# A change to a kernel

A Trainium2 kernel in raw Bass. Each change is traced through the code before it is run; then its result is given, and at the end why.

## The inputs

From the reference program:

~~~python
kernel_name = 'mk_gps_d1_gnn_r8_1a441d'
~~~

The reference program's inputs, by name, type and shape:

~~~text
x: float32 [6250, 256]
src: int32 [100000]
dst: int32 [100000]
L0_gnn_weight: float32 [256, 256]
L0_gnn_attn_l: float32 [4, 64]
L0_gnn_attn_r: float32 [4, 64]
L0_mix_w_qkv: float32 [1536, 256]
L0_mix_w_out: float32 [256, 512]
L0_mix_b_out: float32 [256]
L0_ffn_router_w1: float32 [256, 128]
L0_ffn_router_b1: float32 [128]
L0_ffn_router_w2: float32 [128, 6]
L0_ffn_router_b2: float32 [6]
L0_ffn_expert_w1: float32 [6, 256, 256]
L0_ffn_expert_b1: float32 [6, 256]
L0_ffn_expert_w2: float32 [6, 256, 256]
L0_ffn_expert_b2: float32 [6, 256]
L0_ffn_expert_w3: float32 [6, 256, 256]
L0_ffn_expert_b3: float32 [6, 256]
~~~

## The kernel

This version passes the check below. Parts that the changes do not touch are left out, as marked.

~~~python
import concourse.bass as bass
from concourse import mybir
from contextlib import ExitStack
FP32 = mybir.dt.float32
FP32R = mybir.dt.float32r
I32 = mybir.dt.int32
ALU = mybir.AluOpType
ACT = mybir.ActivationFunctionType
AX = mybir.AxisListType
N, D = 6250, 256
GH, GC = 4, 64
MH, MC = 8, 64
MI = MH * MC
E, F, RH = 6, 256, 128
EPS = 1e-5
P = 125
T = N // P
KC = D // 128
CH = 5
CHUNKS = T // CH
XB = 4
PR = T // 2
KB, VB, LAG = 4, 3, 3
XTW = D + GH
GW = D + 2 * GH
SQ = MC + 1
Q = 10
SIZES = (4, 5, 5, 4, 4, 3)
ENDS = tuple(sum(SIZES[:g + 1]) for g in range(len(SIZES)))
GROUPS = len(SIZES)
RB = 4
SLOTS = 5
S = 128
HB = 2
REG = N + S
EP = 8
NT = (N + E * (S - 1)) // S
PAIRS = NT // HB
U = 7
U1 = 5
EL = 3
ROW = D + 6
C_NMR, C_R, C_W, C_TOK, C_POS = D, D + 1, D + 2, D + 4, D + 5
ROW1 = D + ROW
SKIP = 1 << 20
LW = KC * F
EW = 3 * LW
ROUNDS = 3 * E
AL_STEPS, R_STEPS = 6, 20
ROUTE_STEPS = (0, 1, 9, 14)
ROUTE = {end - 1: g for g, end in enumerate(ENDS)}
STATS_AT = {c: max(0, -(-(CH * c - 7) // 2)) for c in range(2, CHUNKS)}
PREP_EPS, PREP_BO, PREP_W = 1, 15, 20
POOL_C = 14
def group_of(i):
    return next(g for g in range(GROUPS) if i < ENDS[g])
def tiles_of(g):
    return range(2 * (ENDS[g] - SIZES[g]), 2 * ENDS[g])
def gps_layer(nc, x, src, dst, w_kv, w_q, w_oT, b_out, w_g, a_l, a_r, rw1, rb1, rw2, rb2,
              ew1, eb1, ew2, eb2, ew3, eb3, out):
    ctx = ExitStack()
    with ctx:
        def sb(name, shape, dt=FP32):
            return ctx.enter_context(nc.sbuf_tensor(name, shape, dt))
        def sem(name):
            return ctx.enter_context(nc.semaphore(name))
        def placed(name, shape, dt=FP32):
            at = -(-nc.sbuf_base // 32) * 32
            return sb(name, shape, dt), at
        def over(name, shape, at, dt=FP32):
            return nc.alloc_sbuf_tensor_at(name, shape, dt, offset=at)[:, :]
        xt_tab = nc.dram_tensor("xt_tab", (N, XTW), FP32, kind="Internal").ap()
        al_tab = nc.dram_tensor("al_tab", (N, GH), FP32, kind="Internal").ap()
        tab0 = nc.dram_tensor("tab0", (E * REG + S, ROW), FP32, kind="Internal").ap()
        tab1 = nc.dram_tensor("tab1", (E * REG + S, ROW1), FP32, kind="Internal").ap()
        wt_h = nc.dram_tensor("wt_h", (E, 128, EW), FP32, kind="Internal").ap()
        wt_l = nc.dram_tensor("wt_l", (E, 128, EW), FP32, kind="Internal").ap()
# ... lines 78 to 93 left out
        skip_rows = sb("skip_rows", [128, ROW1])
# ... lines 95 to 97 left out
        work = sb("work", [128, 6 * MI])
# ... lines 99 to 156 left out
        NTT = NT
        NM = -(-N // S)
# ... lines 159 to 170 left out
        tab_row = sb("tab_row", [1, 2, NTT], I32)
        tab_e = sb("tab_e", [1, 2, NTT], I32)
        fill = sb("fill", [1, 2, EP], I32)
        rb = [(arena, weight_in)[u >= U1][:, at:at + HB * ROW1].rearrange("p (b n) -> p b n", b=HB)
              for u in range(U) for at in (u % U1 * HB * ROW1,)]
        WT = HB * KC * S
        xe = staged[:, 0:2 * HB * D].rearrange("p (a b n) -> p a b n", a=2, b=HB)
        def halves(rows, at):
            return rows[:, at:at + WT].rearrange("p (b c n) -> p b c n", b=HB, c=KC)
        def rows_of(rows, at):
            return rows[:, at:at + HB * F].rearrange("p (b n) -> p b n", b=HB)
        hs1, hs2 = rows_of(work, 0), rows_of(work, HB * F)
        b3w = [rows_of(work, HB * F * (2 + b)) for b in range(2)]
        b3_sb = xring[:, 0:E * D]
# ... lines 185 to 187 left out
        in_h, h1_h, h2_h = [halves(now_h, WT * i) for i in range(3)]
        in_l, h1_l, h2_l = [halves(now_l, WT * i) for i in range(3)]
        be = [over(f"be{q}", [128, E * F], at) for q, at in enumerate((wkv_h_at, wkv_l_at))]
        kv_ps = [ctx.enter_context(nc.psum_tensor(f"kv_ps{b}", [128, 2 * MI], FP32)) for b in range(2)]
        pt = [ctx.enter_context(nc.psum_tensor(f"pt{b}", [128, 512], FP32)) for b in range(2)]
        xt_ps = ctx.enter_context(nc.psum_tensor("xt_ps", [128, 512], FP32))
        d_ps = ctx.enter_context(nc.psum_tensor("d_ps", [128, 512], FP32))
        def quad(bank):
            return bank[:, 0:WT].rearrange("p (b c n) -> p b c n", b=HB, c=KC)
        def two_rows(bank):
            return bank[:, 0:HB * F].rearrange("p (b n) -> p b n", b=HB)
# ... lines 199 to 204 left out
        tin_ps, th1_ps, th2_ps = quad(pt[0]), quad(pt[1]), quad(xt_ps)
        l1_ps, l2_ps = two_rows(banks[0]), two_rows(banks[1])
        l3_ps = [two_rows(banks[2 + b]) for b in range(2)]
# ... lines 208 to 236 left out
        cnt_done, tstep, tab_done, fill_out = sem("cnt_done"), sem("tstep"), sem("tab_done"), [sem(f"fill_out{k}") for k in range(2)]
        fill_ready = sem("fill_ready")
        r_in = [sem(f"r_in{u}") for u in range(U)]
        xe_done, tin_done, in_h_done, in_l_done = sem("xe_done"), sem("tin_done"), sem("in_h_done"), sem("in_l_done")
        l1_done, hs1_done, th1_done = sem("l1_done"), sem("hs1_done"), sem("th1_done")
        h1_h_done, h1_l_done = sem("h1_h_done"), sem("h1_l_done")
        l2_done, hs2_done, th2_done = sem("l2_done"), sem("hs2_done"), sem("th2_done")
        h2_h_done, h2_l_done = sem("h2_h_done"), sem("h2_l_done")
        l3_done, y_done, b3w_ready, b3w_done = sem("l3_done"), sem("y_done"), sem("b3w_ready"), sem("b3w_done")
        z_out = [sem(f"z_out{u}") for u in range(U)]
# ... lines 247 to 250 left out
        STORE = 16 * 3
        WIDE = (slice(0, 112), slice(112, P))
        def loaded(c):
            return x_in[c % XB], 32 * (c // XB + 1)
        def cv_tile(r):
            return 2 + 5 * r // 2
        def scattered(g):
            return 16 * sum(2 * SIZES[a] for a in range(g % RB, g + 1, RB))
        def experts(engine, regs, k, j):
            part = regs[(j // EL) % 2]
            engine.load(part, tab_e[0:1, k, j * HB:(j + EL) * HB])
            return [engine.snap(reg, min_val=0, max_val=E - 1) for reg in part]
        def expert_regs(engine, name):
            return [[engine.alloc_register(f"{name}{h}_{i}") for i in range(EL * HB)] for h in range(2)]
        def tiles(engine, k, regs, step):
            es = {}
            for j in range(-1, PAIRS + 2):
                if has(j) and j % EL == 0:
                    for i, e in enumerate(experts(engine, regs, k, j)):
                        es[j + i // HB, i % HB] = e
                step(j, es)
        def turn(n):
            return n // U
        def uses(u, n):
            return (n - u + U - 1) // U
        def has(j):
            return 0 <= j < PAIRS
        block = ctx.enter_context(nc.Block())
        @block.sync
        def _(sp):
            def chunks(w):
                return w.rearrange("(c p) n -> p c n", p=128)
            def wide(to, frm, signal):
                for part in WIDE:
                    sp.dma_start(to[part], frm[part]).then_inc(signal, 16)
            def put(r):
                e, at = r // 3, (r % 3) * LW
                for tab, half in ((wt_h, cv_h[r % 2].bitcast(FP32)), (wt_l, cv_l[r % 2])):
                    sp.dma_start(tab[e, :, at:at + LW], half).then_inc(cv_out[r % 2], 16)
            def take(r):
                sp.dma_start(cv_raw[r % 2].rearrange("p (c n) -> p c n", c=KC),
                             (ew1, ew2, ew3)[r % 3][r // 3].rearrange("(c p) n -> p c n", p=128)).then_inc(raw_in[r % 2], 16)
            def load_x(c):
                wide(xc[c % XB], x_t[:, c * CH:(c + 1) * CH, :], x_in[c % XB])
# ... lines 295 to 331 left out
            def load_x2(i):
                wide(x2in[:, i % SLOTS, :, :], x_t[:, 2 * i:2 * i + 2, :], x2_in[i % SLOTS])
# ... lines 334 to 337 left out
            for layer, b in enumerate((eb1, eb2)):
                sp.dma_start(be[layer], b.rearrange("e n -> (e n)").partition_broadcast(128)).then_inc(be_in, 16)
            for b in range(2):
                sp.wait_ge(cv_out[b], 16 * ROUNDS)
            for i in range(PR):
# ... lines 343 to 345 left out
                if i % 3 == 2 and i // 3 < E:
                    e = i // 3
                    sp.wait_ge(ma_done, i + 1)
                    for new, tab in ((we_h, wt_h), (we_l, wt_l)):
                        sp.dma_start(new[:, e * EW:(e + 1) * EW].bitcast(FP32), tab[e]).then_inc(we_in, 16)
            sp.wait_ge(y2_done, PR)
            sp.dma_start(b3_sb, eb3.rearrange("e n -> (e n)").partition_broadcast(128)).then_inc(b3_in, 16)
            sp.wait_ge(pool_c, POOL_C)
            for k in range(2):
                tab = (tab0, tab1)[k]
                sp.dma_start(tab[E * REG:E * REG + S, :], skip_rows[:, ROW1 - tab.shape[1]:ROW1]).then_inc(fill_out[k], 16)
            sp.wait_ge(fill_ready, 1)
            end_regs = [sp.alloc_register(f"end{e}") for e in range(E)]
            def fill_up(k):
                tab = (tab0, tab1)[k]
                rows = skip_rows[:, ROW1 - tab.shape[1]:ROW1]
                sp.load(end_regs, fill[0:1, k, 0:E])
                for reg in end_regs:
                    end = sp.snap(reg, min_val=0, max_val=(E - 1) * REG + N)
                    sp.dma_start(tab[bass.ds(end, S), :], rows).then_inc(fill_out[k], 16)
            fill_up(0)
            sp.wait_ge(tab_done, 1)
            sp.wait_ge(fill_out[0], 16 * (E + 1))
            for g in range(GROUPS - RB, GROUPS):
                sp.wait_ge(sc_out[g % RB], scattered(g))
            def load(k, j):
                tab = (tab0, tab1)[k]
                n = k * PAIRS + j
                for h in range(HB):
                    first = sp.value_load(tab_row[0:1, k, j * HB + h:j * HB + h + 1], min_val=0, max_val=E * REG)
                    if h == 0 and turn(n) > 0:
                        sp.wait_ge(z_out[n % U], turn(n) * 16 * HB)
                    sp.dma_start(rb[n % U][:, h, ROW1 - tab.shape[1]:ROW1], tab[bass.ds(first, S), :]).then_inc(r_in[n % U], 16)
            for k in range(2):
                if k == 1:
                    sp.wait_ge(tab_done, 2)
                    for u in range(U):
                        sp.wait_ge(z_out[u], 16 * HB * uses(u, PAIRS))
                    sp.wait_ge(fill_out[1], 16 * (E + 1))
                for j in range(PAIRS):
                    load(k, j)
                    if k == 0 and j == U - 1:
                        fill_up(1)
            for u in range(U):
                sp.wait_ge(z_out[u], 16 * HB * uses(u, 2 * PAIRS))
        @block.gpsimd
        def _(pool):
# ... lines 393 to 396 left out
            for old in (x_h, x_l):
                pool.memset(old[:, :, :, P:128].bitcast(FP32), 0.0).then_inc(pool_c, 1)
            def normal(t):
                c = t // CH
                if t % CH == 0:
                    pool.wait_ge(fin_done, 2 * c + 2)
                if t >= 4:
                    pool.wait_ge(pt_ready, t - 3)
                at = c % 2 * CH + t % CH
                pool.tensor_scalar(xn[:, t % 4, :], xc[c % XB][:, t % CH, :], rs[:, at:at + 1], nmr[:, at:at + 1],
                                   ALU.mult, ALU.add).then_inc(xn_ready, 1)
            def kv_lower(part):
                half, c = part // 2, part % 2
                cols = slice(half * MI, half * MI + MI)
                pool.wait_ge(kv_hd, half + 1)
                pool.tensor_tensor(wkv_l[:, c, cols], kv_raw[:, c, cols], wkv_h[:, c, cols].bitcast(FP32),
                                   ALU.subtract).then_inc(kv_ld, 1)
            for t in range(T):
                normal(t)
# ... lines 416 to 444 left out
            pool.iota(jj[:, :], pattern=[[1, NTT]], base=0, channel_multiplier=0,
                      allow_small_or_imprecise_dtypes=True).then_inc(pool_c, 1)
            pool.memset(skip_rows[:, 0:D + C_TOK], 0.0).then_inc(pool_c, 1)
            pool.iota(skip_rows[:, D + C_TOK:ROW1].bitcast(I32), pattern=[[0, 2]], base=SKIP,
                      channel_multiplier=0).then_inc(pool_c, 1)
            for g in range(GROUPS):
                pool.wait_ge(row_ready, g + 1)
                for j in range(2 * SIZES[g]):
                    pool.indirect_dma_start(out=tab0, out_offset=bass.IndirectOffsetOnAxis(ap=pos0[:, g % RB, j:j + 1], axis=0),
                                            in_=xr[g % RB][:, j, :], in_offset=None).then_inc(sc_out[g % RB], 16)
            for k in range(2):
                def third_bias(j):
                    n = k * PAIRS + j
                    for h in range(HB):
                        row = rb[n % U][:, h, :]
                        pool.wait_ge(b3w_ready, n * HB + h + 1)
                        pool.tensor_tensor(row[:, 0:D], b3w[n % 2][:, h, :], row[:, D:2 * D] if k == 0 else row[:, 0:D],
                                           ALU.add).then_inc(b3w_done, 1)
                def scatter(j):
                    u = (k * PAIRS + j) % U
                    for h in range(HB):
                        pool.wait_ge(y_done, (k * PAIRS + j) * HB + h + 1)
                        if k == 0:
                            pool.indirect_dma_start(
                                out=tab1, out_offset=bass.IndirectOffsetOnAxis(
                                    ap=rb[u][:, h, D + C_POS:D + C_POS + 1].bitcast(I32), axis=0),
                                in_=rb[u][:, h, :], in_offset=None, bounds_check=E * REG - 1, oob_is_err=False
                            ).then_inc(z_out[u], 16)
                        else:
                            pool.indirect_dma_start(
                                out=out, out_offset=bass.IndirectOffsetOnAxis(
                                    ap=rb[u][:, h, D + C_TOK:D + C_TOK + 1].bitcast(I32), axis=0),
                                in_=rb[u][:, h, 0:D], in_offset=None, bounds_check=N - 1, oob_is_err=False
                            ).then_inc(z_out[u], 16)
                for j in range(PAIRS + 2):
                    if has(j):
                        third_bias(j)
                    if has(j - 2):
                        scatter(j - 2)
        @block.scalar
        def _(act):
            def stdev(c):
                part = slice(c % 2 * CH, c % 2 * CH + CH)
                act.wait_ge(ag_done, (c + 1) * CH)
                act.activation(sd[:, part], mv[:, part, 1], ACT.Sqrt, bias=eps_sb[0:P, 0:1]).then_inc(sd_done, 1)
            def upper(i):
                act.wait_ge(pt_ready, 2 * i + 2)
                act.activation(x_h[:, 2 * i:2 * i + 2, :, 0:P], quad(pt[i % 2])[:, :, :, 0:P], ACT.Copy).then_inc(xh_ready, 1)
            def table(t):
                act.wait_ge(xt_ready, t + 1)
                if t % CH == 0 and t >= 2 * CH:
                    act.wait_ge(xt_out[t // CH % 2], STORE * (t // CH // 2))
                act.activation(xts[:, t % (2 * CH), :], banks[t % 4][0:P, 0:GW], ACT.Copy).then_inc(xts_done, 1)
            act.wait_ge(prep, PREP_EPS)
            stdev(0)
            act.wait_ge(wg_c, 1)
            act.activation(wg_h[:, :, :], wg_raw, ACT.Copy).then_inc(wg_hd, 1)
            upper(0)
            stdev(1)
# ... lines 504 to 521 left out
            def exps():
                act.activation(al[:, 2, :, :], al[:, 1, :, :], ACT.Exp).then_inc(ex_done, 1)
# ... lines 524 to 553 left out
            def step(i):
                if 0 <= i - 2 < PR:
                    act.wait_ge(rh_done, i - 1)
                    act.activation(rhT[:, :], rh_ps[:, 0:2 * P], ACT.Relu, bias=rb1_sb[:, 0:1]).then_inc(rhT_done, 1)
                if i < PR:
                    part = slice(i % 2 * 2, i % 2 * 2 + 2)
                    act.wait_ge(ag2_done, 2 * i + 2)
                    act.activation(sd[:, part], mv[:, part, 1], ACT.Sqrt, bias=eps_sb[0:P, 0:1]).then_inc(sd2_done, 1)
                if 0 <= i - 1 < PR:
                    g, q = group_of(i - 1), (i - 1) % 2
                    act.wait_ge(fin2_done, 2 * i)
                    if i >= 3:
                        act.wait_ge(t2_done, i - 2)
                    for h in range(2):
                        row = xr[g % RB][:, 2 * (i - 1) + h - tiles_of(g)[0], :]
                        act.activation(xnr[:, q, h, :], row[:, 0:D], ACT.Identity, bias=row[:, C_NMR:C_NMR + 1],
                                       scale=row[:, C_R:C_R + 1]).then_inc(xn2_done, 1)
                    act.wait_ge(t2_done, i)
                    act.activation(xTr[:, :, :, 0:P], quad(pt[q])[:, :, :, 0:P], ACT.Copy).then_inc(xT2_done, 1)
                if i - 2 in ROUTE:
                    b = ROUTE[i - 2]
                    n = 2 * SIZES[b]
                    act.wait_ge(lgx_ready, b + 1)
                    act.activation(lg[:, 2, 0:n, :], lg[:, 1, 0:n, :], ACT.Exp).then_inc(ex2_done, 1)
                if i - 4 in ROUTE:
                    b = ROUTE[i - 4]
                    n = 2 * SIZES[b]
                    act.wait_ge(d_ready, b + 1)
                    act.activation(tw[:, 5, 0:n], tw[:, 4, 0:n], ACT.Exp).then_inc(ex3_done, 1)
            for i in range(PR + 6):
                step(i)
            act.wait_ge(tab_done, 2)
            act_e = expert_regs(act, "act_e")
            act.wait_ge(b3_in, 16)
            for k in range(2):
                def normal(j):
                    n = k * PAIRS + j
                    act.wait_ge(r_in[n % U], 16 * HB * (turn(n) + 1))
                    for h in range(HB):
                        row = rb[n % U][:, h, :]
                        act.activation(xe[:, j % 2, h, :], row[:, D:2 * D], ACT.Identity,
                                       bias=row[:, D + C_NMR:D + C_NMR + 1],
                                       scale=row[:, D + C_R:D + C_R + 1]).then_inc(xe_done, 1)
                def third_bias(j, es):
                    n = k * PAIRS + j
                    if n >= 2:
                        act.wait_ge(b3w_done, (n - 1) * HB)
                    for h in range(HB):
                        w = D + C_W + k
                        act.activation(b3w[n % 2][:, h, :], b3_sb[:, bass.ds(es[j, h] * D, D)], ACT.Copy,
                                       scale=rb[n % U][:, h, w:w + 1]).then_inc(b3w_ready, 1)
                def step(j, es):
                    done = k * PAIRS + j + 1
                    if has(j + 1):
                        act.wait_ge(tin_done, done + 1)
                        act.activation(in_h, tin_ps, ACT.Copy).then_inc(in_h_done, 1)
                    if has(j + 2):
                        normal(j + 2)
                    if has(j):
                        act.wait_ge(th1_done, done)
                        act.activation(h1_h, th1_ps, ACT.Relu).then_inc(h1_h_done, 1)
                    if has(j - 1):
                        act.wait_ge(th2_done, done - 1)
                        act.activation(h2_h, th2_ps, ACT.Relu).then_inc(h2_h_done, 1)
                    if has(j):
                        third_bias(j, es)
                normal(0)
                tiles(act, k, act_e, step)
        @block.vector
        def _(dve):
            done = [0]
            def link(ins):
                done[0] += 1
                ins.then_inc(prep, 1)
                dve.wait_ge(prep, done[0])
            def bc(ap, n):
                return ap.unsqueeze(len(ap.shape)).to_broadcast([*ap.shape, n])
            def stats(tt):
# ... lines 632 to 643 left out
            def finish(c):
# ... lines 645 to 649 left out
                dve.wait_ge(fin_done, 2 * c + 1)
                dve.scalar_tensor_tensor(nmr[:, part], mv[:, part, 0], -1.0, rs[:, part], ALU.mult, ALU.mult).then_inc(fin_done, 1)
            def lower(i):
                dve.wait_ge(xh_ready, i + 1)
# ... lines 654 to 747 left out
            def lower_cv(r):
                dve.wait_ge(cvh_done, r + 1)
                dve.tensor_tensor(cv_l[r % 2], cv_raw[r % 2], cv_h[r % 2].bitcast(FP32), ALU.subtract).then_inc(cvl_done, 1)
# ... lines 751 to 884 left out
            tlink(dve.tensor_tensor(cnt[:, :, :], ends_ps, ebase[0:1, :, :], ALU.subtract))
            dve.tensor_copy(fill[:, :, :], ends_ps).then_inc(fill_ready, 1)
            ce = cnt[:, :, :].rearrange("p k e -> p (k e)")
            nc_v = ncmp.rearrange("p k e m -> p (k e) m")
# ... lines 889 to 893 left out
            for k in range(2):
# ... lines 895 to 904 left out
                tlink(dve.tensor_copy(tab_row[:, k, :], tf[:, 6, k, :]))
                dve.tensor_copy(tab_e[:, k, :], tf[:, 7, k, :]).then_inc(tab_done, 1)
            dve.wait_ge(tab_done, 2)
            dve_e = expert_regs(dve, "dve_e")
            dve.wait_ge(be_in, 32)
            for k in range(2):
                def plus_bias(rows, outp, layer, j, es, finished):
                    for h in range(HB):
                        dve.tensor_tensor(rows[:, h, :], outp[:, h, :], be[layer][:, bass.ds(es[j, h] * F, F)], ALU.add).then_inc(finished, 1)
                def plus_rows(j):
                    n = k * PAIRS + j
                    dve.wait_ge(l3_done, n + 1)
                    dve.wait_ge(b3w_done, (n + 1) * HB)
                    for h in range(HB):
                        row, w = rb[n % U][:, h, :], D + C_W + k
                        dve.scalar_tensor_tensor(row[:, 0:D], l3_ps[n % 2][:, h, :], row[:, w:w + 1], row[:, 0:D],
                                                 ALU.mult, ALU.add).then_inc(y_done, 1)
                def step(j, es):
                    done = k * PAIRS + j + 1
                    if has(j):
                        dve.wait_ge(l1_done, done)
                        plus_bias(hs1, l1_ps, 0, j, es, hs1_done)
                    if has(j + 1):
                        dve.wait_ge(in_h_done, done + 1)
                        dve.tensor_tensor(in_l, tin_ps, in_h.bitcast(FP32), ALU.subtract).then_inc(in_l_done, 1)
                    if has(j - 1):
                        dve.wait_ge(l2_done, done - 1)
                        plus_bias(hs2, l2_ps, 1, j - 1, es, hs2_done)
                    if has(j):
                        dve.wait_ge(h1_h_done, done)
                        dve.scalar_tensor_tensor(h1_l, th1_ps, 0.0, h1_h.bitcast(FP32), ALU.max, ALU.subtract).then_inc(h1_l_done, 1)
                    if has(j - 2):
                        plus_rows(j - 2)
                    if has(j - 1):
                        dve.wait_ge(h2_h_done, done - 1)
                        dve.scalar_tensor_tensor(h2_l, th2_ps, 0.0, h2_h.bitcast(FP32), ALU.max, ALU.subtract).then_inc(h2_l_done, 1)
                tiles(dve, k, dve_e, step)
        @block.tensor
        def _(pe):
            pe.wait_ge(pool_c, 4)
            def turn_in(i):
                for h in range(2):
# ... lines 947 to 951 left out
                    last.then_inc(pt_ready, 1)
            def product(outp, t, w_h, w_l):
                for c in range(KC):
                    pe.matmul(outp, x_h[:, t, c, :], w_h(c), start=c == 0, stop=False)
# ... lines 956 to 1069 left out
            pe.wait_ge(we_in, 32 * E)
            pe.wait_ge(tab_done, 2)
            pe_e = expert_regs(pe, "pe_e")
            def turned(outp, rows):
                for h in range(HB):
                    for c in range(KC):
                        last = pe.transpose(outp[:, h, c, :], rows[:, h, c * 128:(c + 1) * 128], ident[:, :])
                return last
            def expert_layer(outp, layer, hi, lo, e):
                at = e * EW + layer * LW
                for c in range(KC):
                    w = bass.ds(at + c * F, F)
                    pe.matmul(outp, hi[:, c, :], we_h[:, w], start=c == 0, stop=False)
                    pe.matmul(outp, hi[:, c, :], we_l[:, w], start=False, stop=False)
                    last = pe.matmul(outp, lo[:, c, :], we_h[:, w], start=False, stop=c == KC - 1)
                return last
            for k in range(2):
                def step(j, es):
                    done = k * PAIRS + j + 1
                    if has(j):
                        pe.wait_ge(in_l_done, done)
                        for h in range(HB):
                            last = expert_layer(l1_ps[:, h, :], 0, in_h[:, h, :, :], in_l[:, h, :, :], es[j, h])
                        last.then_inc(l1_done, 1)
                    if has(j + 1):
                        pe.wait_ge(xe_done, (done + 1) * HB)
                        turned(tin_ps, xe[:, (j + 1) % 2, :, :]).then_inc(tin_done, 1)
                    if has(j - 1):
                        pe.wait_ge(h1_l_done, done - 1)
                        for h in range(HB):
                            last = expert_layer(l2_ps[:, h, :], 1, h1_h[:, h, :, :], h1_l[:, h, :, :], es[j - 1, h])
                        last.then_inc(l2_done, 1)
                    if has(j):
                        pe.wait_ge(hs1_done, done * HB)
                        turned(th1_ps, hs1).then_inc(th1_done, 1)
                    if has(j - 2):
                        n = done - 3
                        pe.wait_ge(h2_l_done, n + 1)
                        if n >= 2:
                            pe.wait_ge(y_done, (n - 1) * HB)
                        for h in range(HB):
                            last = expert_layer(l3_ps[n % 2][:, h, :], 2, h2_h[:, h, :, :], h2_l[:, h, :, :], es[j - 2, h])
                        last.then_inc(l3_done, 1)
                    if has(j - 1):
                        pe.wait_ge(hs2_done, (done - 1) * HB)
                        turned(th2_ps, hs2).then_inc(th2_done, 1)
                tiles(pe, k, pe_e, step)
def kernel(**inputs):
    import numpy as np
    import concourse.bacc as bacc
    from concourse.bass_utils import run_bass_kernel_spmd as run
    wqkv = np.asarray(inputs["L0_mix_w_qkv"])
    given = {
        "x": inputs["x"], "src": inputs["src"], "dst": inputs["dst"],
        "w_kv": wqkv[MI:].T, "w_q": wqkv[:MI], "w_oT": np.asarray(inputs["L0_mix_w_out"]).T,
        "b_out": inputs["L0_mix_b_out"], "w_g": inputs["L0_gnn_weight"],
        "a_l": inputs["L0_gnn_attn_l"], "a_r": inputs["L0_gnn_attn_r"],
        "rw1": inputs["L0_ffn_router_w1"], "rb1": inputs["L0_ffn_router_b1"],
        "rw2": inputs["L0_ffn_router_w2"], "rb2": inputs["L0_ffn_router_b2"],
        "ew1": inputs["L0_ffn_expert_w1"], "eb1": inputs["L0_ffn_expert_b1"],
        "ew2": inputs["L0_ffn_expert_w2"], "eb2": inputs["L0_ffn_expert_b2"],
        "ew3": inputs["L0_ffn_expert_w3"], "eb3": inputs["L0_ffn_expert_b3"],
    }
    nc = bacc.Bacc("TRN2", target_bir_lowering=False, num_devices=1)
    arrays, aps = {}, []
    for name, a in given.items():
        a = np.ascontiguousarray(a)
        arrays[f"in_{name}"] = a
        aps.append(nc.dram_tensor(f"in_{name}", a.shape, mybir.dt.from_np(a.dtype), kind="ExternalInput").ap())
    out = nc.dram_tensor("out_x", (N, D), FP32, kind="ExternalOutput").ap()
    gps_layer(nc, *aps, out)
    r = run(nc, [arrays], core_ids=[0])
    return r.results[0]["out_x"]
~~~

## The check

Each version is built for the chip and then run in the instruction-level simulator with its race detector on. The run must end, and the outputs must be finite and agree with the reference within bounds. A version can fail by a data race, a semaphore race, a deadlock, NaN or inf, wrong values, a read of memory that it has not written, or a refusal by the build. The simulator fills memory that was never written with NaN and refuses most reads of bytes that still belong to an earlier tile.

## Change 1, to the kernel above

~~~diff
--- before.py
+++ after.py
@@ -42,6 +42,9 @@
 ROW = D + 6
 C_NMR, C_R, C_W, C_TOK, C_POS = D, D + 1, D + 2, D + 4, D + 5
 ROW1 = D + ROW
+ALL = 2 * PAIRS
+AHEAD = 5
+YB = 4
 SKIP = 1 << 20
 LW = KC * F
 EW = 3 * LW
@@ -72,7 +75,8 @@
         xt_tab = nc.dram_tensor("xt_tab", (N, XTW), FP32, kind="Internal").ap()
         al_tab = nc.dram_tensor("al_tab", (N, GH), FP32, kind="Internal").ap()
         tab0 = nc.dram_tensor("tab0", (E * REG + S, ROW), FP32, kind="Internal").ap()
-        tab1 = nc.dram_tensor("tab1", (E * REG + S, ROW1), FP32, kind="Internal").ap()
+        tab1 = nc.dram_tensor("tab1", (E * REG + S, ROW), FP32, kind="Internal").ap()
+        half = nc.dram_tensor("half", (E * REG + S, D), FP32, kind="Internal").ap()
         wt_h = nc.dram_tensor("wt_h", (E, 128, EW), FP32, kind="Internal").ap()
         wt_l = nc.dram_tensor("wt_l", (E, 128, EW), FP32, kind="Internal").ap()
         ident = sb("ident", [128, 128])
@@ -180,7 +184,7 @@
         def rows_of(rows, at):
             return rows[:, at:at + HB * F].rearrange("p (b n) -> p b n", b=HB)
         hs1, hs2 = rows_of(work, 0), rows_of(work, HB * F)
-        b3w = [rows_of(work, HB * F * (2 + b)) for b in range(2)]
+        yw = [rows_of(work, HB * F * (2 + b)) for b in range(YB)]
         b3_sb = xring[:, 0:E * D]
         we_h, we_l = over("we_h", [128, E * EW], x_h_at, FP32R), over("we_l", [128, E * EW], x_l_at, FP32R)
         now_h, now_l = [over(f"now_{q}", [128, 3 * WT], at + 4 * E * EW, FP32R)
@@ -235,14 +239,14 @@
         sc_out = [sem(f"sc_out{b}") for b in range(RB)]
         we_in, be_in, b3_in = sem("we_in"), sem("be_in"), sem("b3_in")
         cnt_done, tstep, tab_done, fill_out = sem("cnt_done"), sem("tstep"), sem("tab_done"), [sem(f"fill_out{k}") for k in range(2)]
-        fill_ready = sem("fill_ready")
-        r_in = [sem(f"r_in{u}") for u in range(U)]
+        fill_ready, second_out = sem("fill_ready"), [sem(f"second_out{u}") for u in range(U)]
+        r_in, p_in = [sem(f"r_in{u}") for u in range(U)], [sem(f"p_in{u}") for u in range(U)]
         xe_done, tin_done, in_h_done, in_l_done = sem("xe_done"), sem("tin_done"), sem("in_h_done"), sem("in_l_done")
         l1_done, hs1_done, th1_done = sem("l1_done"), sem("hs1_done"), sem("th1_done")
         h1_h_done, h1_l_done = sem("h1_h_done"), sem("h1_l_done")
         l2_done, hs2_done, th2_done = sem("l2_done"), sem("hs2_done"), sem("th2_done")
         h2_h_done, h2_l_done = sem("h2_h_done"), sem("h2_l_done")
-        l3_done, y_done, b3w_ready, b3w_done = sem("l3_done"), sem("y_done"), sem("b3w_ready"), sem("b3w_done")
+        l3_done, y_done, b3w_ready, xb_done, sum_done = sem("l3_done"), sem("y_done"), sem("b3w_ready"), sem("xb_done"), sem("sum_done")
         z_out = [sem(f"z_out{u}") for u in range(U)]
         x_t = x.rearrange("(p t) n -> p t n", t=T)
         xt_t = xt_tab.rearrange("(p t) n -> p t n", t=T)
@@ -256,25 +260,30 @@
             return 2 + 5 * r // 2
         def scattered(g):
             return 16 * sum(2 * SIZES[a] for a in range(g % RB, g + 1, RB))
-        def experts(engine, regs, k, j):
-            part = regs[(j // EL) % 2]
+        def experts(engine, regs, n):
+            k, j = n // PAIRS, n % PAIRS
+            part = regs[(n // EL) % 2]
             engine.load(part, tab_e[0:1, k, j * HB:(j + EL) * HB])
             return [engine.snap(reg, min_val=0, max_val=E - 1) for reg in part]
         def expert_regs(engine, name):
             return [[engine.alloc_register(f"{name}{h}_{i}") for i in range(EL * HB)] for h in range(2)]
-        def tiles(engine, k, regs, step):
+        def tiles(engine, regs, step):
             es = {}
-            for j in range(-1, PAIRS + 2):
-                if has(j) and j % EL == 0:
-                    for i, e in enumerate(experts(engine, regs, k, j)):
-                        es[j + i // HB, i % HB] = e
-                step(j, es)
+            for n in range(-1, ALL + 2):
+                if has(n) and n % EL == 0:
+                    for i, e in enumerate(experts(engine, regs, n)):
+                        es[n + i // HB, i % HB] = e
+                step(n, es)
         def turn(n):
             return n // U
-        def uses(u, n):
-            return (n - u + U - 1) // U
-        def has(j):
-            return 0 <= j < PAIRS
+        def has(n):
+            return 0 <= n < ALL
+        def halves_in(n):
+            return len(range(n % U + -(-(PAIRS - n % U) // U) * U, n + 1, U))
+        def emptied(n):
+            return z_out[n % U], 16 * HB * (turn(n) + 1)
+        def copied(u, n):
+            return second_out[u], 16 * HB * len(range(u, n + 1, U))
         block = ctx.enter_context(nc.Block())
         @block.sync
         def _(sp):
@@ -353,41 +362,57 @@
             sp.wait_ge(pool_c, POOL_C)
             for k in range(2):
                 tab = (tab0, tab1)[k]
-                sp.dma_start(tab[E * REG:E * REG + S, :], skip_rows[:, ROW1 - tab.shape[1]:ROW1]).then_inc(fill_out[k], 16)
+                sp.dma_start(tab[E * REG:E * REG + S, :], skip_rows[:, D:ROW1]).then_inc(fill_out[k], 16)
+            sp.dma_start(half[E * REG:E * REG + S, :], skip_rows[:, 0:D]).then_inc(fill_out[1], 16)
             sp.wait_ge(fill_ready, 1)
             end_regs = [sp.alloc_register(f"end{e}") for e in range(E)]
             def fill_up(k):
                 tab = (tab0, tab1)[k]
-                rows = skip_rows[:, ROW1 - tab.shape[1]:ROW1]
+                rows = skip_rows[:, D:ROW1]
                 sp.load(end_regs, fill[0:1, k, 0:E])
                 for reg in end_regs:
                     end = sp.snap(reg, min_val=0, max_val=(E - 1) * REG + N)
                     sp.dma_start(tab[bass.ds(end, S), :], rows).then_inc(fill_out[k], 16)
+                    if k == 1:
+                        sp.dma_start(half[bass.ds(end, S), :], skip_rows[:, 0:D]).then_inc(fill_out[k], 16)
             fill_up(0)
             sp.wait_ge(tab_done, 1)
             sp.wait_ge(fill_out[0], 16 * (E + 1))
             for g in range(GROUPS - RB, GROUPS):
                 sp.wait_ge(sc_out[g % RB], scattered(g))
-            def load(k, j):
-                tab = (tab0, tab1)[k]
-                n = k * PAIRS + j
+            def load_rows(n):
+                k, j = n // PAIRS, n % PAIRS
                 for h in range(HB):
                     first = sp.value_load(tab_row[0:1, k, j * HB + h:j * HB + h + 1], min_val=0, max_val=E * REG)
-                    if h == 0 and turn(n) > 0:
-                        sp.wait_ge(z_out[n % U], turn(n) * 16 * HB)
-                    sp.dma_start(rb[n % U][:, h, ROW1 - tab.shape[1]:ROW1], tab[bass.ds(first, S), :]).then_inc(r_in[n % U], 16)
-            for k in range(2):
-                if k == 1:
-                    sp.wait_ge(tab_done, 2)
-                    for u in range(U):
-                        sp.wait_ge(z_out[u], 16 * HB * uses(u, PAIRS))
-                    sp.wait_ge(fill_out[1], 16 * (E + 1))
-                for j in range(PAIRS):
-                    load(k, j)
-                    if k == 0 and j == U - 1:
-                        fill_up(1)
-            for u in range(U):
-                sp.wait_ge(z_out[u], 16 * HB * uses(u, 2 * PAIRS))
+                    if h == 0 and n >= U:
+                        sp.wait_ge(*emptied(n - U))
+                        if n - U < PAIRS:
+                            sp.wait_ge(*copied(n % U, n - U))
+                    if h == 0 and n == PAIRS:
+                        sp.wait_ge(tab_done, 2)
+                        sp.wait_ge(fill_out[1], 32 * (E + 1))
+                        for u in range(U):
+                            sp.wait_ge(*copied(u, PAIRS - 1))
+                    sp.dma_start(rb[n % U][:, h, D:ROW1], (tab0, tab1)[k][bass.ds(first, S), :]).then_inc(r_in[n % U], 16)
+            def load_half(n):
+                for h in range(HB):
+                    j = (n - PAIRS) * HB + h
+                    first = sp.value_load(tab_row[0:1, 1, j:j + 1], min_val=0, max_val=E * REG)
+                    sp.dma_start(rb[n % U][:, h, 0:D], half[bass.ds(first, S), :]).then_inc(p_in[n % U], 16)
+            late = PAIRS
+            for n in range(ALL):
+                load_rows(n)
+                if n == U - 1:
+                    fill_up(1)
+                if n >= PAIRS + U - 1:
+                    while late < min(n - 3, ALL):
+                        load_half(late)
+                        late += 1
+            while late < ALL:
+                load_half(late)
+                late += 1
+            for n in range(ALL - U, ALL):
+                sp.wait_ge(*emptied(n))
         @block.gpsimd
         def _(pool):
             pool.memset(ident[:, :], 0.0).then_inc(pool_c, 1)
@@ -452,35 +477,55 @@
                 for j in range(2 * SIZES[g]):
                     pool.indirect_dma_start(out=tab0, out_offset=bass.IndirectOffsetOnAxis(ap=pos0[:, g % RB, j:j + 1], axis=0),
                                             in_=xr[g % RB][:, j, :], in_offset=None).then_inc(sc_out[g % RB], 16)
-            for k in range(2):
-                def third_bias(j):
-                    n = k * PAIRS + j
-                    for h in range(HB):
-                        row = rb[n % U][:, h, :]
-                        pool.wait_ge(b3w_ready, n * HB + h + 1)
-                        pool.tensor_tensor(row[:, 0:D], b3w[n % 2][:, h, :], row[:, D:2 * D] if k == 0 else row[:, 0:D],
-                                           ALU.add).then_inc(b3w_done, 1)
-                def scatter(j):
-                    u = (k * PAIRS + j) % U
-                    for h in range(HB):
-                        pool.wait_ge(y_done, (k * PAIRS + j) * HB + h + 1)
-                        if k == 0:
-                            pool.indirect_dma_start(
-                                out=tab1, out_offset=bass.IndirectOffsetOnAxis(
-                                    ap=rb[u][:, h, D + C_POS:D + C_POS + 1].bitcast(I32), axis=0),
-                                in_=rb[u][:, h, :], in_offset=None, bounds_check=E * REG - 1, oob_is_err=False
-                            ).then_inc(z_out[u], 16)
-                        else:
-                            pool.indirect_dma_start(
-                                out=out, out_offset=bass.IndirectOffsetOnAxis(
-                                    ap=rb[u][:, h, D + C_TOK:D + C_TOK + 1].bitcast(I32), axis=0),
-                                in_=rb[u][:, h, 0:D], in_offset=None, bounds_check=N - 1, oob_is_err=False
-                            ).then_inc(z_out[u], 16)
-                for j in range(PAIRS + 2):
-                    if has(j):
-                        third_bias(j)
-                    if has(j - 2):
-                        scatter(j - 2)
+            def second_rows(n):
+                u = n % U
+                pool.wait_ge(r_in[u], 16 * HB * (turn(n) + 1))
+                for h in range(HB):
+                    pool.indirect_dma_start(
+                        out=tab1, out_offset=bass.IndirectOffsetOnAxis(
+                            ap=rb[u][:, h, D + C_POS:D + C_POS + 1].bitcast(I32), axis=0),
+                        in_=rb[u][:, h, D:ROW1], in_offset=None, bounds_check=E * REG - 1, oob_is_err=False
+                    ).then_inc(second_out[u], 16)
+            def put_half(n):
+                u = n % U
+                for h in range(HB):
+                    pool.wait_ge(y_done, n * HB + h + 1)
+                    pool.indirect_dma_start(
+                        out=half, out_offset=bass.IndirectOffsetOnAxis(
+                            ap=rb[u][:, h, D + C_POS:D + C_POS + 1].bitcast(I32), axis=0),
+                        in_=yw[n % YB][:, h, :], in_offset=None, bounds_check=E * REG - 1, oob_is_err=False
+                    ).then_inc(z_out[u], 16)
+            def residual(n):
+                pool.wait_ge(r_in[n % U], 16 * HB * (turn(n) + 1))
+                for h in range(HB):
+                    pool.wait_ge(b3w_ready, n * HB + h + 1)
+                    pool.tensor_tensor(yw[n % YB][:, h, :], yw[n % YB][:, h, :], rb[n % U][:, h, D:2 * D],
+                                       ALU.add).then_inc(xb_done, 1)
+            def put_rows(n):
+                u = n % U
+                pool.wait_ge(p_in[u], 16 * HB * halves_in(n))
+                for h in range(HB):
+                    row = rb[u][:, h, :]
+                    at = (n - PAIRS) * HB + h + 1
+                    pool.wait_ge(y_done, n * HB + h + 1)
+                    pool.tensor_tensor(row[:, 0:D], yw[n % YB][:, h, :], row[:, 0:D], ALU.add).then_inc(sum_done, 1)
+                    pool.wait_ge(sum_done, at)
+                    pool.indirect_dma_start(
+                        out=out, out_offset=bass.IndirectOffsetOnAxis(
+                            ap=row[:, D + C_TOK:D + C_TOK + 1].bitcast(I32), axis=0),
+                        in_=row[:, 0:D], in_offset=None, bounds_check=N - 1, oob_is_err=False
+                    ).then_inc(z_out[u], 16)
+            for n in range(AHEAD):
+                second_rows(n)
+            for n in range(PAIRS):
+                put_half(n)
+                if n + AHEAD < PAIRS:
+                    second_rows(n + AHEAD)
+            residual(PAIRS)
+            for n in range(PAIRS, ALL):
+                if n + 1 < ALL:
+                    residual(n + 1)
+                put_rows(n)
         @block.scalar
         def _(act):
             def stdev(c):
@@ -585,40 +630,40 @@
             act.wait_ge(tab_done, 2)
             act_e = expert_regs(act, "act_e")
             act.wait_ge(b3_in, 16)
-            for k in range(2):
-                def normal(j):
-                    n = k * PAIRS + j
-                    act.wait_ge(r_in[n % U], 16 * HB * (turn(n) + 1))
-                    for h in range(HB):
-                        row = rb[n % U][:, h, :]
-                        act.activation(xe[:, j % 2, h, :], row[:, D:2 * D], ACT.Identity,
-                                       bias=row[:, D + C_NMR:D + C_NMR + 1],
-                                       scale=row[:, D + C_R:D + C_R + 1]).then_inc(xe_done, 1)
-                def third_bias(j, es):
-                    n = k * PAIRS + j
-                    if n >= 2:
-                        act.wait_ge(b3w_done, (n - 1) * HB)
-                    for h in range(HB):
-                        w = D + C_W + k
-                        act.activation(b3w[n % 2][:, h, :], b3_sb[:, bass.ds(es[j, h] * D, D)], ACT.Copy,
-                                       scale=rb[n % U][:, h, w:w + 1]).then_inc(b3w_ready, 1)
-                def step(j, es):
-                    done = k * PAIRS + j + 1
-                    if has(j + 1):
-                        act.wait_ge(tin_done, done + 1)
-                        act.activation(in_h, tin_ps, ACT.Copy).then_inc(in_h_done, 1)
-                    if has(j + 2):
-                        normal(j + 2)
-                    if has(j):
-                        act.wait_ge(th1_done, done)
-                        act.activation(h1_h, th1_ps, ACT.Relu).then_inc(h1_h_done, 1)
-                    if has(j - 1):
-                        act.wait_ge(th2_done, done - 1)
-                        act.activation(h2_h, th2_ps, ACT.Relu).then_inc(h2_h_done, 1)
-                    if has(j):
-                        third_bias(j, es)
-                normal(0)
-                tiles(act, k, act_e, step)
+            def normal(n):
+                act.wait_ge(r_in[n % U], 16 * HB * (turn(n) + 1))
+                for h in range(HB):
+                    row = rb[n % U][:, h, :]
+                    act.activation(xe[:, n % 2, h, :], row[:, D:2 * D], ACT.Identity,
+                                   bias=row[:, D + C_NMR:D + C_NMR + 1],
+                                   scale=row[:, D + C_R:D + C_R + 1]).then_inc(xe_done, 1)
+            def third_bias(n, es):
+                if n >= YB:
+                    old = n - YB
+                    if old < PAIRS:
+                        act.wait_ge(*emptied(old))
+                    else:
+                        act.wait_ge(sum_done, (old - PAIRS + 1) * HB)
+                for h in range(HB):
+                    w = D + C_W + n // PAIRS
+                    act.activation(yw[n % YB][:, h, :], b3_sb[:, bass.ds(es[n, h] * D, D)], ACT.Copy,
+                                   scale=rb[n % U][:, h, w:w + 1]).then_inc(b3w_ready, 1)
+            def step(n, es):
+                if has(n + 1):
+                    act.wait_ge(tin_done, n + 2)
+                    act.activation(in_h, tin_ps, ACT.Copy).then_inc(in_h_done, 1)
+                if has(n + 2):
+                    normal(n + 2)
+                if has(n):
+                    act.wait_ge(th1_done, n + 1)
+                    act.activation(h1_h, th1_ps, ACT.Relu).then_inc(h1_h_done, 1)
+                if has(n - 1):
+                    act.wait_ge(th2_done, n)
+                    act.activation(h2_h, th2_ps, ACT.Relu).then_inc(h2_h_done, 1)
+                if has(n):
+                    third_bias(n, es)
+            normal(0)
+            tiles(act, act_e, step)
         @block.vector
         def _(dve):
             done = [0]
@@ -907,38 +952,38 @@
             dve.wait_ge(tab_done, 2)
             dve_e = expert_regs(dve, "dve_e")
             dve.wait_ge(be_in, 32)
-            for k in range(2):
-                def plus_bias(rows, outp, layer, j, es, finished):
-                    for h in range(HB):
-                        dve.tensor_tensor(rows[:, h, :], outp[:, h, :], be[layer][:, bass.ds(es[j, h] * F, F)], ALU.add).then_inc(finished, 1)
-                def plus_rows(j):
-                    n = k * PAIRS + j
-                    dve.wait_ge(l3_done, n + 1)
-                    dve.wait_ge(b3w_done, (n + 1) * HB)
-                    for h in range(HB):
-                        row, w = rb[n % U][:, h, :], D + C_W + k
-                        dve.scalar_tensor_tensor(row[:, 0:D], l3_ps[n % 2][:, h, :], row[:, w:w + 1], row[:, 0:D],
-                                                 ALU.mult, ALU.add).then_inc(y_done, 1)
-                def step(j, es):
-                    done = k * PAIRS + j + 1
-                    if has(j):
-                        dve.wait_ge(l1_done, done)
-                        plus_bias(hs1, l1_ps, 0, j, es, hs1_done)
-                    if has(j + 1):
-                        dve.wait_ge(in_h_done, done + 1)
-                        dve.tensor_tensor(in_l, tin_ps, in_h.bitcast(FP32), ALU.subtract).then_inc(in_l_done, 1)
-                    if has(j - 1):
-                        dve.wait_ge(l2_done, done - 1)
-                        plus_bias(hs2, l2_ps, 1, j - 1, es, hs2_done)
-                    if has(j):
-                        dve.wait_ge(h1_h_done, done)
-                        dve.scalar_tensor_tensor(h1_l, th1_ps, 0.0, h1_h.bitcast(FP32), ALU.max, ALU.subtract).then_inc(h1_l_done, 1)
-                    if has(j - 2):
-                        plus_rows(j - 2)
-                    if has(j - 1):
-                        dve.wait_ge(h2_h_done, done - 1)
-                        dve.scalar_tensor_tensor(h2_l, th2_ps, 0.0, h2_h.bitcast(FP32), ALU.max, ALU.subtract).then_inc(h2_l_done, 1)
-                tiles(dve, k, dve_e, step)
+            def plus_bias(rows, outp, layer, n, es, finished):
+                for h in range(HB):
+                    dve.tensor_tensor(rows[:, h, :], outp[:, h, :], be[layer][:, bass.ds(es[n, h] * F, F)], ALU.add).then_inc(finished, 1)
+            def weighted(n):
+                dve.wait_ge(l3_done, n + 1)
+                if n < PAIRS:
+                    dve.wait_ge(b3w_ready, (n + 1) * HB)
+                else:
+                    dve.wait_ge(xb_done, (n - PAIRS + 1) * HB)
+                for h in range(HB):
+                    w = D + C_W + n // PAIRS
+                    dve.scalar_tensor_tensor(yw[n % YB][:, h, :], l3_ps[n % 2][:, h, :], rb[n % U][:, h, w:w + 1], yw[n % YB][:, h, :],
+                                             ALU.mult, ALU.add).then_inc(y_done, 1)
+            def step(n, es):
+                if has(n):
+                    dve.wait_ge(l1_done, n + 1)
+                    plus_bias(hs1, l1_ps, 0, n, es, hs1_done)
+                if has(n + 1):
+                    dve.wait_ge(in_h_done, n + 2)
+                    dve.tensor_tensor(in_l, tin_ps, in_h.bitcast(FP32), ALU.subtract).then_inc(in_l_done, 1)
+                if has(n - 1):
+                    dve.wait_ge(l2_done, n)
+                    plus_bias(hs2, l2_ps, 1, n - 1, es, hs2_done)
+                if has(n):
+                    dve.wait_ge(h1_h_done, n + 1)
+                    dve.scalar_tensor_tensor(h1_l, th1_ps, 0.0, h1_h.bitcast(FP32), ALU.max, ALU.subtract).then_inc(h1_l_done, 1)
+                if has(n - 2):
+                    weighted(n - 2)
+                if has(n - 1):
+                    dve.wait_ge(h2_h_done, n)
+                    dve.scalar_tensor_tensor(h2_l, th2_ps, 0.0, h2_h.bitcast(FP32), ALU.max, ALU.subtract).then_inc(h2_l_done, 1)
+            tiles(dve, dve_e, step)
         @block.tensor
         def _(pe):
             pe.wait_ge(pool_c, 4)
@@ -1083,37 +1128,35 @@
                     pe.matmul(outp, hi[:, c, :], we_l[:, w], start=False, stop=False)
                     last = pe.matmul(outp, lo[:, c, :], we_h[:, w], start=False, stop=c == KC - 1)
                 return last
-            for k in range(2):
-                def step(j, es):
-                    done = k * PAIRS + j + 1
-                    if has(j):
-                        pe.wait_ge(in_l_done, done)
-                        for h in range(HB):
-                            last = expert_layer(l1_ps[:, h, :], 0, in_h[:, h, :, :], in_l[:, h, :, :], es[j, h])
-                        last.then_inc(l1_done, 1)
-                    if has(j + 1):
-                        pe.wait_ge(xe_done, (done + 1) * HB)
-                        turned(tin_ps, xe[:, (j + 1) % 2, :, :]).then_inc(tin_done, 1)
-                    if has(j - 1):
-                        pe.wait_ge(h1_l_done, done - 1)
-                        for h in range(HB):
-                            last = expert_layer(l2_ps[:, h, :], 1, h1_h[:, h, :, :], h1_l[:, h, :, :], es[j - 1, h])
-                        last.then_inc(l2_done, 1)
-                    if has(j):
-                        pe.wait_ge(hs1_done, done * HB)
-                        turned(th1_ps, hs1).then_inc(th1_done, 1)
-                    if has(j - 2):
-                        n = done - 3
-                        pe.wait_ge(h2_l_done, n + 1)
-                        if n >= 2:
-                            pe.wait_ge(y_done, (n - 1) * HB)
-                        for h in range(HB):
-                            last = expert_layer(l3_ps[n % 2][:, h, :], 2, h2_h[:, h, :, :], h2_l[:, h, :, :], es[j - 2, h])
-                        last.then_inc(l3_done, 1)
-                    if has(j - 1):
-                        pe.wait_ge(hs2_done, (done - 1) * HB)
-                        turned(th2_ps, hs2).then_inc(th2_done, 1)
-                tiles(pe, k, pe_e, step)
+            def step(n, es):
+                if has(n):
+                    pe.wait_ge(in_l_done, n + 1)
+                    for h in range(HB):
+                        last = expert_layer(l1_ps[:, h, :], 0, in_h[:, h, :, :], in_l[:, h, :, :], es[n, h])
+                    last.then_inc(l1_done, 1)
+                if has(n + 1):
+                    pe.wait_ge(xe_done, (n + 2) * HB)
+                    turned(tin_ps, xe[:, (n + 1) % 2, :, :]).then_inc(tin_done, 1)
+                if has(n - 1):
+                    pe.wait_ge(h1_l_done, n)
+                    for h in range(HB):
+                        last = expert_layer(l2_ps[:, h, :], 1, h1_h[:, h, :, :], h1_l[:, h, :, :], es[n - 1, h])
+                    last.then_inc(l2_done, 1)
+                if has(n):
+                    pe.wait_ge(hs1_done, (n + 1) * HB)
+                    turned(th1_ps, hs1).then_inc(th1_done, 1)
+                if has(n - 2):
+                    m = n - 2
+                    pe.wait_ge(h2_l_done, m + 1)
+                    if m >= 2:
+                        pe.wait_ge(y_done, (m - 1) * HB)
+                    for h in range(HB):
+                        last = expert_layer(l3_ps[m % 2][:, h, :], 2, h2_h[:, h, :, :], h2_l[:, h, :, :], es[m, h])
+                    last.then_inc(l3_done, 1)
+                if has(n - 1):
+                    pe.wait_ge(hs2_done, n * HB)
+                    turned(th2_ps, hs2).then_inc(th2_done, 1)
+            tiles(pe, pe_e, step)
 def kernel(**inputs):
     import numpy as np
     import concourse.bacc as bacc
~~~

### Trace

1. Hunks in order.
 - Constants: `ALL = 2 * PAIRS`, `AHEAD = 5`, `YB = 4`.
 - DRAM: `tab1` narrows to ROW = 262 columns; new `half`, (E*REG+S, 256).
 - SBUF: `b3w` (2 buffers in `work`) becomes `yw` (4 buffers).
 - Semaphores: `second_out` ×7, `p_in` ×7, `xb_done`, `sum_done` in; `b3w_done` out.
 - Helpers: `experts`, `tiles` and `has` now count n from 0 to ALL-1; `uses` goes; `halves_in`, `emptied`, `copied` come.
 - sync: fills for `half`, `load_rows`, `load_half`, new final waits.
 - gpsimd: `second_rows`, `put_half`, `residual`, `put_rows`.
 - scalar, vector, tensor: one run over 54 pairs; the vector result goes to `yw`, not to `rb`.

2. Numbers. NT = (6250+762)//128 = 54, PAIRS = 27, ALL = 54. `yw[3]` ends at 512*5+512 = 3072, the width of `work` (6*512). `yw[2]` and `yw[3]` occupy columns 2048 to 3071. Earlier views of `work` are in left-out lines. The scalar engine first writes `yw` there after `tab_done` 2 and `b3_in`, the latter issued after `y2_done` PR. Nothing printed conflicts.

3. Is the arithmetic still complete? Phase 1 gives yw = w0*b3 + w0*l3, scattered to `half`. Phase 2 gives yw = w1*b3, plus `rb[..D:2*D]` (the x row carried by `tab1`), plus w1*l3, plus the half row. The residual is added once, and both weights are read at D+C_W+n//PAIRS. The row loaded at D:ROW1 is 262 wide and holds NMR, R, both weights, TOK and POS, so the offsets stay right.

4. Fills. `skip_rows[:, D:ROW1]` is 262 wide with SKIP in its last two columns; `skip_rows[:, 0:D]` is zero, 256 wide. `fill_out[1]` gets 16+16, then 6*32 = 192, total 224. The wait is `32 * (E + 1)` = 224, exact. A last tile's padding rows in `half` lie in end..end+S and are therefore written. Tiles at E*REG read the tail fill. Scatters write positions below each end, so they do not meet the fills.

5. `load_rows(27)` calls `value_load` on `tab_row[.., 1, ..]` before its own `sp.wait_ge(tab_done, 2)`. Is this a race against the vector write? The sync engine has already passed `emptied(0)` at n=7. That increment follows `y_done`, which the vector engine gives only after its own `dve.wait_ge(tab_done, 2)`. The read is ordered by that chain. `fill_up(1)` at n=6 reads `fill`, covered by `fill_ready`.

6. Slot reuse in `rb`. For n=7: `emptied(0)` is z_out[0] >= 32, `copied(0, 0)` is second_out[0] >= 32. Readers of slot 0 in phase 1 are `normal` and the bias scale (scalar), the weight scalar (vector), the source of `second_rows` and the two scatters' offsets, all upstream of those two counts. For n=34, n-U = 27 is phase 2: `emptied(27)` follows `put_rows(27)`, which follows `residual(27)` in effect through `xb_done` and `y_done`. Closed.

7. Reads of `tab1` by n=27: `copied(u, 26)` for all seven slots, e.g. u=6 gives 3 uses = 96, u=5 gives 4 = 128. Every second-row scatter has landed before the first read. The DMA page of the Trainium skill says only the full count means the data has landed; these are full counts.

8. Reads of `half`: the first `load_half` comes at n=33. By then `load_rows(27..33)` waited `emptied(20..26)`, one per slot: n=20 is slot 6 at 96, n=26 is slot 5 at 128. All 27 pairs of half scatters have landed. At n=33 `late < 30` issues 27, 28, 29; at n=53 up to 49; the tail loop issues 50 to 53. Each target's 0:D was freed by the earlier `load_rows` of that same n.

9. `p_in` counts: n=27, u=6: start 6+3*7 = 27, length 1. n=28, u=0: start 28, length 1. n=33, u=5: start 33. n=34: length 2. Can a later load fill an earlier wait? The load for n+7 follows `emptied(n)`, hence follows that wait. The same holds for `r_in`, `z_out` and `second_out`, each with one pair in flight per slot.

10. `yw` reuse. `third_bias(4)` waits `emptied(0)`, so the DMA out of `yw[0]` is finished. n=30 waits `emptied(26)`. n=31 waits sum_done >= 2, both adds of pair 27, the last readers of yw[3]. Phase 1 `weighted` waits `b3w_ready`, phase 2 waits `xb_done`; gpsimd waits `b3w_ready` before its in-place add. Each writer is ordered after the previous one. `put_rows` waits `sum_done` before its DMA, with gpsimd the only incrementer.

11. Deadlock, phase 1. `third_bias(n)` needs `put_half(n-4)`, which stands behind `second_rows(n)` on gpsimd. That needs `load_rows(n)`, which needs `emptied(n-7)`. `weighted(n-4)` sits in vector step n-2, whose `h1_h_done` wait needs scalar `normal(n)`: the same load. All point backwards.

12. Deadlock at the seam. `load_rows(27)` needs `second_rows(26)`, queued after `put_half(21)`. That needs vector step 23, thus scalar `normal(25)`, a load already issued. `load_rows(33)` needs `put_half(26)`: vector step 28, `normal(30)`, `load_rows(30)`, `emptied(23)`. Neither needs phase 2 output. `put_rows(27)` then needs `residual(28)` (scalar step 28) and `load_half(27)`, issued before `load_rows(34)` asks for `emptied(27)`. `weighted(29)` waits for `residual(29)`, behind `put_rows(27)`, which needs only step 29 and the half load. No cycle.

13. Steady phase 2: `put_rows(n)` needs vector step n+2, so `normal(n+4)`, so `emptied(n-3)`; `residual(n+1)` needs sum_done for n-3. At n=53 no `residual(54)` is emitted. Closed.

14. Registers: n=27 gives group 9, bank 1; n=24..26 is bank 0; the reload of bank 0 at n=30 follows the last use of es[26] at step 28. The slice (j+3)*2 is at most 54.

15. The removed phase boundary: `xe[:, n % 2]` is rewritten by `normal(n+2)` after `tin_done` n+2, past the turn of tile n. `in_h` is rewritten after that same count, which the tensor engine issues after first-layer n. `hs1` and `l1_ps` keep their order through 26 and 27, since n is continuous on every engine.

16. Legality: the gpsimd adds touch SBUF only; the vector op has one PSUM tensor. Local uses of the name `half` in `put` and `kv_lower` stay inside those functions; an outer rebinding in left-out lines is not visible. The full semaphore total cannot be formed.

17. No fault follows. The riskiest new access is the read of `half` in `load_half(27)` after scatters from gpsimd; `sp.wait_ge(*emptied(n - U))` for n=27..33 closes it. Next is `yw` rewritten under a scatter, closed by `act.wait_ge(*emptied(old))`. The forecast is a pass, with the left-out uses of `work` as the remaining doubt.

Verdict before the run: it passes the check (chance of passing: 84 in 100).

### Result

The version passed the check. It also gave the right result on a Trainium2 chip.

## Why change 1 passed

A near version produced NaN or inf:

~~~text
NonfiniteError: half has 24064 nan elements, 73.4375%
~~~

From that version to this one:

~~~diff
--- before.py
+++ after.py
@@ -364,4 +364,5 @@
                 tab = (tab0, tab1)[k]
                 sp.dma_start(tab[E * REG:E * REG + S, :], skip_rows[:, D:ROW1]).then_inc(fill_out[k], 16)
+            sp.dma_start(half[E * REG:E * REG + S, :], skip_rows[:, 0:D]).then_inc(fill_out[1], 16)
             sp.wait_ge(fill_ready, 1)
             end_regs = [sp.alloc_register(f"end{e}") for e in range(E)]
@@ -373,4 +374,6 @@
                     end = sp.snap(reg, min_val=0, max_val=(E - 1) * REG + N)
                     sp.dma_start(tab[bass.ds(end, S), :], rows).then_inc(fill_out[k], 16)
+                    if k == 1:
+                        sp.dma_start(half[bass.ds(end, S), :], skip_rows[:, 0:D]).then_inc(fill_out[k], 16)
             fill_up(0)
             sp.wait_ge(tab_done, 1)
@@ -388,5 +391,5 @@
                     if h == 0 and n == PAIRS:
                         sp.wait_ge(tab_done, 2)
-                        sp.wait_ge(fill_out[1], 16 * (E + 1))
+                        sp.wait_ge(fill_out[1], 32 * (E + 1))
                         for u in range(U):
                             sp.wait_ge(*copied(u, PAIRS - 1))
~~~

The weakest place is the new table `half`. `load_half` reads S = 128 whole rows per tile, but `put_half` scatters only rows whose C_POS passes `bounds_check=E * REG - 1`, so padding rows get nothing from it. The padding is covered by `sp.dma_start(half[bass.ds(end, S), :], skip_rows[:, 0:D])` for each expert, by the fill at `half[E * REG:E * REG + S, :]` for unused tiles, and by `sp.wait_ge(fill_out[1], 32 * (E + 1))` = 224, which is every fill: 32 + 6*32.

The near version lacks both fills and waits for 112, all the fills it has. Its message counts 24064 NaN elements, 73.4375%: of 128*256 = 32768 elements, 94 rows of 256. So one 128-row read of `half` had 34 written rows and 94 never written. That looks like an expert's partly filled last tile, which the `end` fill covers; the message names no tile, so that is likely. The rule that memory never written holds NaN is the simulator's.

Those padding rows carry TOK = SKIP, so the final scatter's `bounds_check=N - 1` drops them; the near version was likely harmless on a chip, not run. The scatters into `half` are ordered before its reads by `sp.wait_ge(*emptied(n - U))` for n = 27 to 33.

The trace in hindsight. Step 4 decided it: it names the padding rows of `half` and both fills, and recounts 32 + 192 = 224 against `32 * (E + 1)`. Step 8 closes the other risk, the scattered halves: 96 for slot 6 and 128 for slot 5 recount correctly. Step 17 ranks that ordering first and leaves the fills out, although the near run failed there. Step 2 rested on left-out views of `work` and step 4 on left-out position code; step 16 left open an unseen rebinding of `half` and the semaphore total. The pass shows that none of these broke the check, and the chip run gave the right result.

To carry over. When a kernel gains a DRAM table that is scattered row by row but read back in whole 128-row tiles, check that every padding row and every unused tile is filled, and that the wait counts those added fills.
